# A change to a kernel

A Trainium2 kernel in raw Bass. Each change is traced through the code before it is run; then its result is given, and at the end why.

## The inputs

From the reference program:

~~~python
kernel_name = 'mk_decoder_postln_d2_seqx_r4_0580c3'
~~~

The reference program's inputs, by name, type and shape:

~~~text
x: float32 [8, 112, 256]
ctx_768: float32 [8, 375, 192]
L0_attn_Wqkv: float32 [256, 768]
L0_attn_bqkv: float32 [768]
L0_attn_Wout: float32 [256, 256]
L0_attn_bout: float32 [256]
L0_attn_omega: float32 [16, 64]
L0_xattn_Wq: float32 [256, 256]
L0_xattn_bq: float32 [256]
L0_xattn_Wk: float32 [192, 256]
L0_xattn_bk: float32 [256]
L0_xattn_Wv: float32 [192, 256]
L0_xattn_bv: float32 [256]
L0_xattn_W1: float32 [256, 512]
L0_xattn_b1: float32 [512]
L0_xattn_W2: float32 [512, 256]
L0_xattn_b2: float32 [256]
L0_ffn_router_w: float32 [8, 256]
L0_ffn_wg: float32 [8, 256, 1024]
L0_ffn_wu: float32 [8, 256, 1024]
L0_ffn_wd: float32 [8, 1024, 256]
L1_attn_Wq: float32 [256, 256]
L1_attn_Wk: float32 [256, 256]
L1_attn_Wv: float32 [1024, 256]
L1_attn_Wo: float32 [256, 1024]
L1_attn_g_weight: float32 [64]
L1_xattn_w_q: float32 [256, 1024]
L1_xattn_w_k: float32 [192, 1024]
L1_xattn_w_v: float32 [192, 1024]
L1_xattn_w_out: float32 [1024, 256]
L1_xattn_b_out: float32 [256]
L1_ffn_n1_w: float32 [256]
L1_ffn_n2_w: float32 [256]
L1_ffn_wq: float32 [256, 256]
L1_ffn_wk: float32 [256, 256]
L1_ffn_wv: float32 [256, 256]
L1_ffn_wo: float32 [256, 256]
L1_ffn_qn_w: float32 [16]
L1_ffn_kn_w: float32 [16]
L1_ffn_gate_w: float32 [4, 256]
L1_ffn_e0_up: float32 [512, 256]
L1_ffn_e0_down: float32 [256, 512]
L1_ffn_e1_w1: float32 [512, 256]
L1_ffn_e1_w2: float32 [512, 256]
L1_ffn_e1_down: float32 [256, 512]
L1_ffn_e2_l1: float32 [512, 256]
L1_ffn_e2_l2: float32 [512, 512]
L1_ffn_e2_l3: float32 [512, 512]
L1_ffn_e2_l4: float32 [256, 512]
L1_ffn_e3_down: float32 [256, 256]
L1_ffn_e3_up: float32 [512, 256]
L1_ffn_e3_out: float32 [256, 512]
~~~

## The kernel

This version passes the check below. Parts that the changes do not touch are left out, as marked.

~~~python
# ... lines 1 to 3 stand in the diff
from concourse import mybir
F32 = mybir.dt.float32
BF16 = mybir.dt.bfloat16
F16 = mybir.dt.float16
U32 = mybir.dt.uint32
I32 = mybir.dt.int32
ALU = mybir.AluOpType
ACT = mybir.ActivationFunctionType
X = mybir.AxisListType.X
P = 128
B, N, D = 8, 112, 256
T_ = B * N
KC = D // P
S, DC = 375, 192
SCH = 125
NCH = S // SCH
H, DH = 16, 16
DHW = 64
HW = H * DHW
# ... lines 23 to 25 left out
HP = H // 2
# ... lines 27 to 35 left out
WSCALE = 64.0
MSCALE = 256.0
KB = 1024
FMAX = float(np.finfo(np.float32).max)
PARTS = ((0, 0), (0, 1), (1, 0))
CTX_PRODUCTS = ((0, 0), (0, 1), (2, 0), (1, 2), (1, 3))
CH = dict(bq0=0, bk0=2, bq1=4, bk1=6, b1=8, g3=12, n1=13, n2=15, qn=17, kn=18,
          bv1=19)
class Results:
    def __init__(self, sem, by=1):
        self.sem, self.by, self.names, self.value, self.count = sem, by, [], {}, 0
    def plan(self, name):
        self.names.append(name)
        if name is not None:
            assert name not in self.value, name
            self.value[name] = len(self.names) * self.by
    def up(self, *name):
        assert self.names[self.count] == (name or None), (self.names[self.count], name)
        self.count += 1
        return self.sem, self.by
# ... lines 56 to 59 left out
    def planned(self):
        return self.sem, len(self.names) * self.by
class Waits:
    def __init__(self, engine):
        self.engine, self.seen = engine, {}
    def wait_ge(self, *marks):
        for sem, value in marks:
            if value > self.seen.get(sem.name, 0):
                self.seen[sem.name] = value
                self.engine.wait_ge(sem, value)
class Ring:
    def __init__(self, buffers):
        self.buffers, self.freed, self.by_key = buffers, [()] * len(buffers), {}
        self.turn = list(range(len(buffers)))
    def take(self, key, *freed):
        i = next(i for i in self.turn if all(name in r.value for r, name in self.freed[i]))
        self.turn.remove(i)
        self.turn.append(i)
        self.by_key[key] = (i, self.freed[i])
        self.freed[i] = freed
    def __getitem__(self, key):
        return self.buffers[self.by_key[key][0]]
    def free(self, key):
        return [results[name] for results, name in self.by_key[key][1]]
class Region:
    def __init__(self, nc, base, size):
        self.nc, self.base, self.size, self.at = nc, base, size, 0
    def tensor(self, name, shape, dtype=F32):
        size = int(np.prod(shape[1:])) * mybir.dt.size(dtype)
        size += -size % 32
        assert self.at + size <= self.size, (name, self.at, size, self.size)
        t = self.nc.alloc_sbuf_tensor_at(name, list(shape), dtype, offset=self.base + self.at)
        self.at += size
        return t
    def restart(self, at=0):
        self.at = at
def cols(b):
    return slice(b * N, (b + 1) * N)
def heads_of(ap, d):
    return ap.rearrange("p (h d) -> p h d", d=d)
# ... lines 100 to 102 left out
def build(nc, ctx, a, out):
    TE, SC, VE, GP, SY = nc.tensor, nc.scalar, nc.vector, nc.gpsimd, nc.sync
    pe, act, dve, pool, sp = (Waits(e) for e in (TE, SC, VE, GP, SY))
    def results(name, by=1):
        return Results(ctx.enter_context(nc.semaphore(name)), by)
    T, A, V, G = (results(n) for n in ("tensor_done", "scalar_done", "vector_done", "gpsimd_done"))
    engines = dict(T=T, A=A, V=V, G=G)
    plans, placed, rings, steps = [], set(), {}, {}
# ... lines 111 to 119 left out
    def step(what, marks="", bank=None, freed="", cost=0.0):
        steps[what] = (parse(marks), bank, parse(freed), cost)
    def place(unit):
        what, *at = unit
        marks, bank, freed, cost = steps[what]
        for result, name in marks:
            result.plan((name, *at) if name else None)
        if bank:
            rings[bank.replace("#", str(at[0])) if "#" in bank else bank].take(unit, *((r, (n, *at)) for r, n in freed))
        plans[-1].append(unit)
        placed.add(unit)
        spent[0] += cost
    hurry = [False]
    def weave(*streams):
        live, passed = list(streams), 0
        while live:
            for stream in list(live):
                units = next(stream, "end")
                passed = 0 if units else passed + 1
                hurry[0] = passed >= len(live)
                assert passed <= 3 * len(live), "every stream waits for another"
                if units == "end":
                    live.remove(stream)
                    continue
                for unit in units or ():
                    place(unit)
    def until(*units):
        while any(u not in placed for u in units):
            yield None
# ... lines 149 to 153 left out
    def follow(work, items):
        for i in items:
            yield from work(i)
    def follow2(work, items):
        for i in items:
            yield from work(*i)
# ... lines 160 to 166 left out
    START = -(-nc.sbuf_base // 32) * 32
    ARENA = (nc.sbuf_usable_end - START) // 32 * 32
    ctx.enter_context(nc.sbuf_tensor("arena", [P, ARENA], mybir.dt.uint8))
    keep_kb, wts_kb, ring_kb = 36.75, 51, 48
    keep = Region(nc, START, keep_kb * KB)
    wts = Region(nc, START + int(keep_kb * KB), wts_kb * KB)
    ringm = Region(nc, START + int((keep_kb + wts_kb) * KB), ring_kb * KB)
    work = Region(nc, START + int((keep_kb + wts_kb + ring_kb) * KB),
                  ARENA - int((keep_kb + wts_kb + ring_kb) * KB))
# ... lines 176 to 182 left out
    ctx_raw = keep.tensor("ctx_raw", [P, 2, S])
    ctx16 = [keep.tensor(f"ctx16_{i}", [P, 3, S], F16) for i in range(3)]
# ... lines 185 to 190 left out
    before = keep.tensor("before", [N, N])
# ... lines 192 to 205 left out
    class Group:
        def __init__(self, name):
            self.sem, self.count, self.things = ctx.enter_context(nc.semaphore(name)), 0, []
        def load(self, region, name, shape):
            t = region.tensor("w_" + name, shape)
            self.things.append((t, a[name]))
            return t
        def fill(self, name, t):
            self.things.append((t, a[name]))
        @property
        def ready(self):
            return self.sem, 16 * len(self.things)
        def start(self):
            for t, src in self.things:
                SY.dma_start(t[:], src).then_inc(self.sem, 16)
# ... lines 221 to 248 left out
    Wv3 = g_w3.load(wts, "Wv3", [P, KC, HW])
    Wo3 = g_w3.load(wts, "Wo3", [P, HW // P, D])
    early = Region(nc, wts.base + keys_at, 20 * KB)
    s1_kd = [early.tensor(f"s1_kd{i}", [P, HP, S], F16) for i in range(3)]
# ... lines 253 to 262 stand in the diff
        for i, (left, right) in enumerate(pairs):
            last = i == len(pairs) - 1
            ins = TE.matmul(bank, left, right, start=i == 0, stop=last)
            if last and mark:
                ins.then_inc(*mark)
    def split_ctx_weights_scalar(w16, raw, name):
        SC.activation(w16[:, 0::2, :], raw[:], ACT.Copy, scale=WSCALE).then_inc(*A.up(name))
    def split_ctx_weights_vector(w16, raw, name):
        VE.scalar_tensor_tensor(w16[:, 1, :], raw[:, 0, :], WSCALE, w16[:, 0, :],
                                ALU.mult, ALU.subtract).then_inc(*V.up())
        VE.scalar_tensor_tensor(w16[0:64, 3, :], raw[0:64, 1, :], WSCALE, w16[0:64, 2, :],
                                ALU.mult, ALU.subtract).then_inc(*V.up())
        VE.memset(w16[64:128, 3, :], 0.0).then_inc(*V.up(name))
    def x_tok_at(s, b):
        return V["x", s, b] if s >= 0 else g_const.ready
# ... lines 278 to 283 stand in the diff
    step("xTe", "A xT")
# ... lines 285 to 308 left out
    def keys_stage(b):
        return 0 if b < 3 else 1
    def tensor_keys(s, b, c, unit):
        ring = rings[f"misc{s}"]
        pe.wait_ge(V["wkv1",], G["ctx", b], *ring.free(unit))
        mm(ring[unit][:, 0:S], [(Wkv1_16[:, w, c * P:(c + 1) * P], ctx16[b % 3][:, t, :])
                                for t, w in CTX_PRODUCTS], T.up("k1", s, b, c))
    def scalar_keys(s, b, c, unit):
# ... lines 317 to 319 left out
        SC.activation(s1_kf[c][:], rings[f"misc{s}"][unit][:, 0:S], ACT.Identity,
                      scale=1 / WSCALE, bias=ch("bk1", c)).then_inc(*A.up("k1", s, b, c))
# ... lines 322 to 325 left out
        VE.tensor_copy(s1_k16[:, c, 0, :], s1_kf[c][:]).then_inc(*V.up("k1", s, b, c))
# ... lines 327 to 367 left out
    def vector_add(s, b, lo, base, base_at, y):
        dve.wait_ge(T["out", s, b], base_at)
        VE.tensor_tensor(res[:, b, lo:], base[:, b, lo:], y, ALU.add).then_inc(*V.up("nadd", s, b))
# ... lines 371 to 379 left out
    def vector_ends(what, at):
        if what == "k1":
            vector_keys(*at)
        if what == "norm":
            s, b = at
            dve.wait_ge(G["pow", s, b])
            VE.tensor_scalar(x_tok[:, b, :], res[:, b, :], meanvar[:, b, 0:1], rstd[:, b, :],
                             ALU.subtract, ALU.mult).then_inc(*V.up("x", s, b))
# ... lines 388 to 391 left out
    def gpsimd_ends(what, at):
        if what == "k1":
            gpsimd_keys(*at)
        elif what == "bias":
            s, b = at
            t, group = bias_of[s]
            pool.wait_ge(group.ready, x_tok_at(s - 1, b))
            GP.tensor_tensor(res[:, b, :], x_tok[:, b, :], t[:], ALU.add).then_inc(*G.up("bias", s, b))
        elif what == "ctx":
# ... lines 401 to 407 stand in the diff
            pool.wait_ge(G.so_far())
            GP.tensor_tensor(t[:, 2, :], ctx_raw[:, 0, :], t[:, 0, :], ALU.subtract).then_inc(*G.up())
            pool.wait_ge(G.so_far())
            GP.tensor_tensor(t[64:128, 1, :], ctx_raw[64:128, 1, :], t[64:128, 1, :],
                             ALU.subtract).then_inc(*G.up("ctx", i))
            pool.wait_ge(G.so_far())
    def sync_ends(what, at):
        if what in ("kput", "kget"):
            sync_keys(what, *at)
        elif what == "ctx":
# ... lines 418 to 428 stand in the diff
    q_feat = [work.tensor(f"q_feat{i}", [P, H // 2, HALF]) for i in range(2)]
# ... lines 430 to 477 left out
    place(("start",))
    for i in range(SLOTS // HC):
# ... lines 480 to 486 stand in the diff
    def tensor_s0():
        for unit in plans[0]:
            what, *at = unit
            if what == "qk0":
                hf, kind, c = at
                ring = rings["proj0"]
                pe.wait_ge(g_w0.ready, g_x.ready, *ring.free(unit))
# ... lines 494 to 553 left out
        for unit in plans[0]:
# ... lines 555 to 591 left out
        for unit in plans[0]:
# ... lines 593 to 691 left out
    rings.update(s1=Ring([psum[:, 0:2, :]]), t1=Ring([psum[:, 2:4, :]]), o1=banks(4, 1),
                 misc1=banks(5, 3), pT1=Ring(s1_pT))
# ... lines 694 to 714 left out
    def s1_keys(b):
        yield from until(("ctx", b))
        yield from text_keys(1, b)
    def s1_values(b):
        if b >= 2:
# ... lines 720 to 727 stand in the diff
            yield [("q1", b, c)]
        yield [("qput", b)]
# ... lines 730 to 804 left out
        SC.activation(hi, src, ACT.Copy, scale=WSCALE).then_inc(*A.up("hi", e, j, half))
# ... lines 806 to 812 left out
        for unit in plans[1]:
# ... lines 814 to 897 left out
    def scalar_s1():
        fence(act, 1)
        for unit in plans[1]:
# ... lines 901 to 922 left out
            elif what == "st1":
                n, = at
                act.wait_ge(T["st1", n], *rings["pT1"].free(n))
                SC.activation(rings["pT1"][n], rings["t1"][unit][0:SCH, :, 0:NCH * N], ACT.Exp,
                              scale=0.25).then_inc(*A.up("exp1", n))
# ... lines 928 to 957 left out
        for unit in plans[1]:
# ... lines 959 to 1012 left out
    raw = [work.tensor("raw_" + n, [P, k, w]) for n, k, w in MATS]
# ... lines 1014 to 1041 left out
    rings.update(mx2=banks(0, 8), silu2=Ring(silu))
# ... lines 1043 to 1050 left out
    step("einT", "T einT", "mx2", "V elo", 350)
    step("einS", "A ehi, V elo")
    step("up", "T up, A silu, V gate", "mx2", "V gate", 700)
    step("hid", "A hid, V hid")
# ... lines 1055 to 1066 stand in the diff
    for k in range(2):
        for b in range(B):
            for hf in range(2):
                place(("cntmm2", k, b, hf))
            for hf in range(2):
# ... lines 1072 to 1081 stand in the diff
        yield [("ein", e)]
        L_in[e % 2].plan(("ein", e))
# ... lines 1084 to 1106 left out
    def s2_split(e):
        for j in range(3):
            if e >= 2:
                yield from until(("up", e - 2, FT - 1) if j < 2 else ("down1", e - 2))
            yield from split_units(e, j)
# ... lines 1112 to 1117 stand in the diff
    def tensor_s2():
        fence(pe, 2)
        ring = rings["mx2"]
        for unit in plans[2]:
            what, *at = unit
            if what == "logits2":
                pe.wait_ge(g_w2.ready, x_ch_at(1, B - 2), x_ch_at(1, B - 1))
                for b in range(B):
# ... lines 1126 to 1131 stand in the diff
                i = ring.by_key[unit][0]
                for t in range(B):
# ... lines 1134 to 1168 left out
    def scalar_s2():
        fence(act, 2)
# ... lines 1171 to 1177 stand in the diff
                x, = at
                act.wait_ge(T["turn2", x])
                dst = partT[:] if x == 0 else pickT[:, x - 1, :, :].rearrange("p b n -> p (b n)")
                SC.activation(dst, psum16[:, ring.by_key[unit][0], 0:T_],
                              ACT.Copy).then_inc(*A.up("turn2", x))
# ... lines 1183 to 1191 left out
            elif what == "einS":
# ... lines 1193 to 1196 left out
                SC.activation(e_inT[e % 2][:, 0],
                              ring[("einT", e)][:, 0:KC * CAP].rearrange("p (c s) -> p c s", c=KC),
                              ACT.Copy).then_inc(*A.up("ehi", e))
            elif what == "up":
# ... lines 1201 to 1203 left out
                SC.activation(s[:, f % 2, :], ring[unit][:, 0:CAP], ACT.Silu,
                              scale=1 / WSCALE).then_inc(*A.up("silu", e, f))
            elif what == "hid":
# ... lines 1207 to 1210 left out
                SC.activation(hid0[e % 2][:, 0, f:f + 2, :], rings["silu2"][(e, f)],
                              ACT.Copy).then_inc(*A.up("hid", e, f))
            elif what == "split":
                scalar_split(*at)
    def vector_s2():
        fence(dve, 2)
        ring = rings["mx2"]
        junk_at, turn = [(T.sem, 0)] * 3, 0
# ... lines 1219 to 1225 stand in the diff
                VE.memset(cnt[:], 0.0).then_inc(*V.up())
                dve.wait_ge(T["lg2",])
                VE.tensor_reduce(mx, lg, X, ALU.max).then_inc(*V.up())
                dve.wait_ge(V.so_far())
                VE.tensor_tensor(logit[:], lg, wide(mx), ALU.subtract).then_inc(*V.up("lgs2"))
# ... lines 1231 to 1337 left out
            elif what == "hid":
                e, f = at
                dve.wait_ge(A["hid", e, f])
                VE.tensor_tensor(hid0[e % 2][:, 1, f:f + 2, :], rings["silu2"][(e, f)],
                                 hid0[e % 2][:, 0, f:f + 2, :], ALU.subtract).then_inc(*V.up("hid", e, f))
            elif what == "down1":
# ... lines 1344 to 1348 left out
                VE.tensor_scalar(e_out[i][:].rearrange("p t d -> p (t d)"), ring[("down0", e)][0:HC, :],
                                 1 / WSCALE, None, ALU.mult).then_inc(*V.up("eo", e))
# ... lines 1351 to 1362 left out
    def sync_s2():
        fence(sp, 2)
        g_w3.start()
        for j, (n, _, _) in enumerate(MATS):
            SY.dma_start(raw[j][:], a[n][1]).then_inc(*L_exp[j].up("expert", 1, j))
        for what, *at in plans[2]:
            if what == "load":
# ... lines 1370 to 1380 stand in the diff
    s3_q = [work.tensor(f"s3_q{i}", [P, KC, HPT, 2, N]) for i in range(2)]
    s3_k = [work.tensor(f"s3_k{i}", [P, KC, 2, N]) for i in range(2)]
    s3_v = [work.tensor(f"s3_v{i}", [N, 2, HW], F16) for i in range(2)]
    s3_a16 = [work.tensor(f"s3_a16_{i}", [N, 2, 4, N], F16)[:] for i in range(3)]
    s3_a = [work.tensor(f"s3_a{i}", [N, 4, N])[:] for i in range(3)]
    s3_y = [work.tensor(f"s3_y{i}", [N, HW]) for i in range(2)]
    s3_y2 = [work.tensor(f"s3_y2_{i}", [N, HW // 2]) for i in range(2)]
    s3_yT = [work.tensor(f"s3_yT{i}", [P, HW // P, N]) for i in range(2)]
    s3_ms = [work.tensor(f"s3_ms{i}", [N, H]) for i in range(2)]
# ... lines 1390 to 1400 stand in the diff
    bias_of[4] = (bout4, g_w4)
    NG = 7
    got = [spent_w.tensor(f"got{i}", [N, 2, D]) for i in range(NG)]
    L_get = [results(f"dma_get{i}", 16) for i in range(NG)]
    rings.update(misc3=banks(0, 4), y3=banks(4, 4), a3=Ring(s3_a), a316=Ring(s3_a16))
# ... lines 1406 to 1412 left out
    step("y3", "T y3", cost=900)
    step("sq3", "A y2, V ms")
    step("rms3", "V rms, G rms")
# ... lines 1416 to 1422 stand in the diff
        yield [("combine", 2, b)]
        if b + 2 < B:
            place(("get", b + 2))
# ... lines 1426 to 1450 left out
    def s3_out(b):
# ... lines 1452 to 1460 left out
        yield from rest(REST)
# ... lines 1462 to 1470 stand in the diff
    place(("get", 0))
    place(("get", 1))
    place(("wo3",))
    weave(*(follow(s3_combine, range(j, B, 4)) for j in range(4)),
# ... lines 1475 to 1477 left out
    def tensor_s3():
        fence(pe, 3)
        for unit in plans[3]:
            what, *at = unit
            if what == "qk3":
                b, c = at
                bank = rings["misc3"][unit]
                pe.wait_ge(g_w3.ready, x_ch_at(2, b), x_ch_at(2, b + 1), *rings["misc3"].free(unit))
# ... lines 1486 to 1528 left out
    def scalar_s3():
        fence(act, 3)
        for unit in plans[3]:
            what, *at = unit
            if what == "qk3":
                b, c = at
                act.wait_ge(V["q3", b, c])
                SC.activation(s3_k[b // 2 % 2][:, c].rearrange("p b n -> p (b n)"),
                              rings["misc3"][unit][:, 2 * N:4 * N], ACT.Copy).then_inc(*A.up("k3", b, c))
            elif what == "v3":
                b, c = at
                if b >= 2:
                    act.wait_ge(T["y3", b - 2, 3])
                act.wait_ge(T["v3", b, c])
                SC.activation(s3_v[b % 2][:, 0, c * 512:(c + 1) * 512], rings["misc3"][unit][0:N, :],
                              ACT.Copy).then_inc(*A.up("v3", b, c))
            elif what == "s3":
# ... lines 1546 to 1551 left out
                SC.activation(q16[:, 0], q, ACT.Copy).then_inc(*A.up("hi3", b, g))
            elif what == "sq3":
                b, j = at
                act.wait_ge(T["y3", b, 2 * j + 1])
# ... lines 1556 to 1559 left out
            elif what == "yT3e":
                b, t0 = at
                act.wait_ge(T["yT3", b, t0])
                bank = rings["misc3"][("yT3", b, t0)]
                SC.activation(s3_yT[b % 2][:, t0:t0 + 4, :],
# ... lines 1565 to 1574 stand in the diff
        fence(dve, 3)
        for unit in plans[3]:
# ... lines 1577 to 1588 left out
            elif what == "qk3":
                b, c = at
                if b >= 4:
                    dve.wait_ge(T["y3", b - 3, 3])
                dve.wait_ge(T["qk3", b, c], g_const.ready)
# ... lines 1594 to 1598 left out
            elif what == "v3":
# ... lines 1600 to 1602 left out
                VE.scalar_tensor_tensor(s3_v[b % 2][:, 1, part_], rings["misc3"][unit][0:N, :], 1.0,
                                        s3_v[b % 2][:, 0, part_], ALU.mult,
                                        ALU.subtract).then_inc(*V.up("v3", b, c))
            elif what == "s3":
# ... lines 1607 to 1612 left out
                VE.tensor_tensor(q16[:, 1], q, q16[:, 0], ALU.subtract).then_inc(*V.up("lo3", b, g))
# ... lines 1614 to 1623 left out
            elif what == "scale3":
# ... lines 1625 to 1629 left out
                VE.tensor_tensor(heads_of(s3_y[i][:, j * 512:(j + 1) * 512], DHW),
                                 heads_of(rings["y3"][(b, j)][0:N, :], DHW),
                                 s3_rms[i][:, j * 8:(j + 1) * 8].unsqueeze(2).to_broadcast([N, 8, DHW]),
                                 ALU.mult).then_inc(*V.up("scaled", b, j))
            elif what == "out":
# ... lines 1635 to 1648 stand in the diff
        fence(pool, 3)
        pool.wait_ge(L_eout[0]["eout", E0 - 2], L_eout[1]["eout", E0 - 1])
        for what, *at in plans[3]:
# ... lines 1652 to 1660 left out
            elif what == "wo3":
                pool.wait_ge(g_w3.ready)
# ... lines 1663 to 1669 left out
                                 ALU.pow).then_inc(*G.up("rms", b))
            else:
                gpsimd_ends(what, at)
    def sync_s3():
        fence(sp, 3)
        g_w4.start()
    stage()
    work.restart()
    wts.restart()
    ffn_w = {}
    late = Region(nc, ringm.base + 40 * KB, 8 * KB)
# ... lines 1681 to 1684 left out
    for name, shape in (("e0_up", [P, KC, HID]), ("e1_w1", [P, KC, HID]), ("e1_w2", [P, KC, HID]),
                        ("e2_l1", [P, KC, HID]), ("e2_l2", [P, HT, HID]), ("e2_l3", [P, HT, HID]),
                        ("e3_down", [P, KC, D]), ("e3_up", [P, KC, HID]), ("e0_down", [P, HT, KEPT]),
                        ("e1_down", [P, HT, KEPT]), ("e2_l4", [P, HT, KEPT]),
                        ("e3_out", [P, HT, KEPT])):
# ... lines 1690 to 1696 stand in the diff
    s4_sum = [work.tensor(f"s4_sum{i}", [N, H]) for i in range(2)]
    TO_T, TO_O = 2, 3
    rings.update(s4=banks(0, 3), t4=banks(3, 2), o4=banks(5, 1), misc4=banks(6, 2),
                 p4=Ring(s4_p), pT4=Ring(s4_pT))
    step("sc4", "T sc4, V maxa4, V maxb4, A expa4, A expb4", cost=500)
    step("trA4", "T tr4, A pT4", "t4", "A pT4", 320)
    step("trV4", "T tr4, V pT4", "t4", "V pT4", 320)
    step("nm4", "V +1, V nma4, V nmb4")
# ... lines 1705 to 1732 stand in the diff
            if n < B * HP and p == 0:
                yield from until(("k4", b, HW // P - 1), ("q4", b - b % 2, HW // P - 1))
            t, o = n - TO_T, n - TO_O
            if 0 <= t < B * HP:
                for h, what in ((2 * t, "trA4"), (2 * t + 1, "trV4")):
                    rings["pT4"].take(h, (T, ("av4", t)))
                    place((what, h))
            if o > 0 and o % 4 == 0:
                place(("oT4", (o - 1) // HP, (o - 1) % HP // 4))
            if 0 < n <= B * HP:
                place(("nm4", n - 1))
            if n < B * HP:
                for j, name in enumerate(("expa4", "expb4")):
                    rings["s4"].take((n, j), (A, (name, n)))
                    rings["p4"].take(2 * n + j, (T, ("tr4", 2 * n + j)))
# ... lines 1748 to 1754 stand in the diff
        yield from until(("oT4", b, 1))
# ... lines 1756 to 1762 stand in the diff
        fence(pe, 4)
        for unit in plans[4]:
# ... lines 1765 to 1780 stand in the diff
                mm(rings["misc4"][unit][:, 0:2 * N],
                   [(Wq4[:, k, t * P:(t + 1) * P], x_ch[:, k, b * N:(b + 2) * N])
                    for k in range(KC)], T.up("q4", b, t))
            elif what == "sc4":
# ... lines 1785 to 1787 left out
                pe.wait_ge(V["k4", b, HW // P - 1], V["q4", b - b % 2, HW // P - 1],
# ... lines 1789 to 1795 left out
            elif what in ("trA4", "trV4"):
# ... lines 1797 to 1799 left out
                for c in range(NCH):
                    ins = TE.transpose(rings["t4"][unit][0:SCH, c * N:(c + 1) * N],
                                       p[:, c * SCH:(c + 1) * SCH], ident[0:N, 0:N])
                ins.then_inc(*T.up("tr4", h))
# ... lines 1804 to 1816 stand in the diff
            elif what == "out":
                s, b = at
                pe.wait_ge(A["oT4", b, 1], *rings["misc4"].free(unit))
# ... lines 1820 to 1823 left out
    def scalar_s4():
        fence(act, 4)
        for unit in plans[4]:
            what, *at = unit
            if what == "k4":
                b, t = at
                if b >= 2:
                    act.wait_ge(T["sc4", (b - 1) * HP - 1])
# ... lines 1832 to 1844 stand in the diff
                    act.wait_ge(T["sc4", (b - 2) * HP - 1])
                act.wait_ge(T["q4", b, t])
                SC.activation(s4_q[b // 2 % 2][:, t, 0, :], rings["misc4"][unit][:, 0:2 * N], ACT.Copy,
                              scale=DHW ** -0.5).then_inc(*A.up("q4", b, t))
            elif what == "trA4":
                h, = at
                act.wait_ge(T["tr4", h], *rings["pT4"].free(h))
                SC.activation(rings["pT4"][h], rings["t4"][unit][0:SCH, 0:NCH * N],
                              ACT.Copy).then_inc(*A.up("pT4", h))
# ... lines 1854 to 1862 left out
            elif what == "oT4":
# ... lines 1864 to 1866 left out
                act.wait_ge(T["av4", b * HP + 4 * q + 3])
                SC.activation(s4_attT[:, 4 * q:4 * q + 4, :],
                              rings["o4"][2 * b + q][:, 0:4 * N].rearrange("p (t n) -> p t n", n=N),
                              ACT.Copy).then_inc(*A.up("oT4", b, q))
            else:
                scalar_ends(what, at, unit)
    def vector_s4():
        fence(dve, 4)
        for unit in plans[4]:
# ... lines 1876 to 1879 left out
                VE.scalar_tensor_tensor(s4_k[b % 2][:, t, 1, :], rings["misc4"][unit][:, 0:S], 1 / WSCALE,
                                        s4_k[b % 2][:, t, 0, :], ALU.mult,
                                        ALU.subtract).then_inc(*V.up("k4", b, t))
# ... lines 1883 to 1886 left out
                VE.scalar_tensor_tensor(q[:, t, 1, :], rings["misc4"][unit][:, 0:2 * N], DHW ** -0.5,
                                        q[:, t, 0, :], ALU.mult, ALU.subtract).then_inc(*V.up("q4", b, t))
            elif what == "trV4":
                h, = at
                dve.wait_ge(T["tr4", h], *rings["pT4"].free(h))
                VE.tensor_copy(rings["pT4"][h],
                               rings["t4"][unit][0:SCH, 0:NCH * N]).then_inc(*V.up("pT4", h))
# ... lines 1894 to 1923 left out
    def sync_s4():
        fence(sp, 4)
# ... lines 1926 to 1932 stand in the diff
    xf = work.tensor("xf", [P, KC, T_])
    xf16 = ringm.tensor("xf16", [P, 2, KC, T_], F16)
# ... lines 1935 to 1951 left out
    rings.update(misc5=banks(0, 6), o5=banks(6, 2), sc5=Ring(sc5), pT5=Ring(pT5))
# ... lines 1953 to 1973 left out
    w16 = {}
    def split5(region, name):
        w16[name] = region.tensor(name + "_16", [P, 2] + list(ffn_w[name].shape[1:]), F16)
# ... lines 1977 to 2036 left out
        ring = rings["misc5"]
        for unit in plans[5]:
# ... lines 2039 to 2102 left out
    def scalar_split5(name):
        act.wait_ge(g_w5b.ready)
        SC.activation(w16[name][:, 0], ffn_w[name][:], ACT.Copy,
                      scale=WSCALE).then_inc(*A.up("w5", name))
# ... lines 2107 to 2110 left out
    def scalar_s5():
        fence(act, 5)
        ring = rings["misc5"]
        for unit in plans[5]:
# ... lines 2115 to 2122 left out
            elif what == "hT5e":
                act.wait_ge(T["hT5", b])
                for c in range(KC):
                    SC.activation(hT[b % 4][:, c, :], ring[("hT5", b)][:, c * N:(c + 1) * N], ACT.Copy,
                                  scale=ch("n1", c)).then_inc(*(A.up("hT5", b) if c else A.up()))
# ... lines 2128 to 2159 left out
            elif what == "xfT5e":
                act.wait_ge(T["xfT5", b])
                for c in range(KC):
                    SC.activation(xf[:, c, cols(b)], ring[("xfT5", b)][:, c * N:(c + 1) * N], ACT.Copy,
                                  scale=ch("n2", c)).then_inc(*(A.up("xf5", b) if c else A.up()))
# ... lines 2165 to 2171 left out
        ring = rings["misc5"]
        for unit in plans[5]:
# ... lines 2174 to 2292 left out
    rings.update(up6=banks(0, 4), misc6=banks(4, 4), hidden=Ring(hidden), raw5=Ring(raw5))
# ... lines 2294 to 2310 left out
        to = NEXT[name]
# ... lines 2312 to 2385 left out
        for unit in plans[6]:
# ... lines 2387 to 2419 left out
    def scalar_s6():
        fence(act, 6)
        for unit in plans[6]:
# ... lines 2423 to 2426 left out
            elif what == "ly":
                name, hf, f = at
                raw_, dst = rings["raw5"][name, hf, f], rings["hidden"][name, hf]
# ... lines 2430 to 2432 left out
                SC.activation(raw_, rings["up6"][unit][:, 0:HALF], ACT.Gelu,
                              scale=1 / WSCALE).then_inc(*A.up("gelu", *at))
                act.wait_ge(A["gelu", *at])
                SC.activation(dst[:, 0, f, :], raw_, ACT.Copy).then_inc(*A.up("lh", *at))
            elif what == "gt":
                hf, f = at
                raw_, dst = rings["raw5"]["e1", hf, f], rings["hidden"]["e1", hf]
# ... lines 2440 to 2442 left out
                SC.activation(raw_, rings["up6"][unit][:, 0:HALF], ACT.Silu,
                              scale=1 / WSCALE).then_inc(*A.up("silu6", *at))
# ... lines 2445 to 2448 left out
    def vector_s6():
# ... lines 2450 to 2488 left out
        for unit in plans[6]:
# ... lines 2490 to 2507 left out
            elif what == "gt":
                hf, f = at
                raw_ = rings["raw5"]["e1", hf, f]
# ... lines 2511 to 2531 left out
            elif what == "finx":
                b, = at
                dve.wait_ge(G["fpow", b])
                VE.tensor_scalar(res[:, b, :], x_tok[:, b, :], meanvar[:, b, 0:1], rstd[:, b, :],
                                 ALU.subtract, ALU.mult).then_inc(*V.up("fx", b))
            elif what == "split5":
                vector_split5(*at)
    def gpsimd_s6():
        fence(pool, 6)
        for unit in plans[6]:
            what, *at = unit
            if what == "ly":
                name, hf, f = at
                raw_, dst = rings["raw5"][name, hf, f], rings["hidden"][name, hf]
                pool.wait_ge(A["lh", *at])
                GP.tensor_tensor(dst[:, 1, f, :], raw_, dst[:, 0, f, :],
                                 ALU.subtract).then_inc(*G.up("ll", *at))
            elif what == "gt":
                hf, f = at
                raw_, dst = rings["raw5"]["e1", hf, f], rings["hidden"]["e1", hf]
                pool.wait_ge(A["gh", *at])
                GP.tensor_tensor(dst[:, 1, f, :], raw_, dst[:, 0, f, :],
                                 ALU.subtract).then_inc(*G.up("gl", *at))
# ... lines 2555 to 2559 left out
    def sync_s6():
        for what, *at in plans[6]:
            if what == "finx":
                b, = at
                sp.wait_ge(V["fx", b])
                SY.dma_start(out[b], res[:, b, :]).then_inc(*L_out.up("out", b))
# ... lines 2566 to 2571 stand in the diff
                sp.wait_ge(V["q1", b, KC - 1], A["q1", b, KC - 1])
                SY.dma_start(qx[b // 2, :, :, :].rearrange("(c p) t n -> p c t n", p=P),
                             s1_q16[b // 2 % 2][:]).then_inc(*L_qx.up("qx", b))
            elif what == "qget":
                b, = at
                sp.wait_ge(L_qx["qx", b])
                if b >= 4:
                    sp.wait_ge(T["st1", (b - 2) * HP - 1])
# ... lines 2580 to 2586 left out
            elif what == "mput":
                b, = at
                sp.wait_ge(A["mT1", b])
# ... lines 2590 to 2631 left out
    a["ctxT"] = c(ctx_tiles(i["ctx_768"].transpose(2, 0, 1)).transpose(2, 0, 1, 3))
# ... lines 2633 to 2656 left out
    a["Wk4"] = ctx_tiles(i["L1_xattn_w_k"])
    a["Wv4"] = ctx_tiles(i["L1_xattn_w_v"])
# ... lines 2659 to 2693 left out
~~~

## The check

Each version is built for the chip and then run in the instruction-level simulator with its race detector on. The run must end, and the outputs must be finite and agree with the reference within bounds. A version can fail by a data race, a semaphore race, a deadlock, NaN or inf, wrong values, a read of memory that it has not written, or a refusal by the build. The simulator fills memory that was never written with NaN and refuses most reads of bytes that still belong to an earlier tile. The race detector takes semaphore waits and drains, with what follows from them, as order. Queue order serves between TensorE's matmuls and transposes, except in the row-tile case below; on another engine it does not order a compute instruction's write after an earlier compute instruction's read, whatever the distance. It also counts as data races, when nothing orders them, two engines on one PSUM bank and 32-partition quadrant, reads included; two matmuls from different row tiles of one tiling mode into one bank and quadrant; and two Pool instructions in which different Q7 cores both read or both write the same 16 partitions, the cores being counted from each operand's start partition. A wait on an engine's compute instruction covers its earlier compute instructions. Most reads of SBUF or PSUM bytes last written under another tensor's name are refused, padding included.

## Change 1, to the kernel above

~~~diff
--- before.py
+++ after.py
@@ -1,3 +1,4 @@
+import itertools
 from contextlib import ExitStack
 import numpy as np
 import concourse.bass as bass
@@ -253,10 +254,23 @@
     s1_kf = [work.tensor(f"s1_kf{i}", [P, S]) for i in range(2)]
     s1_k16 = work.tensor("s1_k16", [P, KC, 2, S], F16)
     later = work.at
+    spent_w = Region(nc, wts.base, 30 * KB)
+    g_wv4 = Group("dma_wv4")
+    Wv4 = g_wv4.load(spent_w, "Wv4", [P, 2, HW])
+    spent_w.restart(11 * KB)
+    Wv4_16 = spent_w.tensor("Wv4_16", [P, 4, HW], F16)
+    s2_v = [Region(nc, wts.base + at * KB, 4 * KB).tensor(f"s2_v{at}", [SCH, HW])
+            for at in (0, 4, 19, 23)]
+    vx = nc.dram_tensor("values4", [B, NCH, SCH, HW], F32)
+    L_vput = [results(f"dma_v_put{i}", 16) for i in range(4)]
+    L_vget = [results(f"dma_v_get{i}", 16) for i in range(3)]
     kx = nc.dram_tensor("k_halves", [B, D, 2, S], F16)
     L_kx = results("dma_k_put", 16)
     L_kd = [results(f"dma_k_get{i}", 16) for i in range(3)]
     L_ctx, L_zero, L_put, L_out = (results("dma_" + n, 16) for n in ("ctx", "zero", "put", "result"))
+    L_cput = [results(f"dma_ctx_put{i}", 16) for i in range(3)]
+    L_cget = [results(f"dma_ctx_get{i}", 16) for i in range(3)]
+    cx = nc.dram_tensor("text_halves", [B, P, 3 * S], F16)
     L_in = [results(f"dma_e_in{i}", 16) for i in range(2)]
     L_eout = [results(f"dma_e_out{i}", 16) for i in range(2)]
     def mm(bank, pairs, mark=None):
@@ -278,6 +292,15 @@
     def x_ch_at(s, b):
         return A["xT", s, b] if s >= 0 else g_x.ready
     step("ctx", "G +3, G ctx")
+    step("cput")
+    step("cget")
+    def place_ctx(i):
+        if i >= 3 * B:
+            return
+        for what in ("ctx", "cput") if i < B else ("cget",):
+            place((what, i))
+    def ctx_at(i):
+        return G["ctx", i] if i < B else L_cget[i % 3]["cget", i]
     step("bias", "G bias")
     step("norm", "V x")
     step("xT", "T xT", "misc#", "A xT", cost=250)
@@ -401,7 +424,7 @@
             i, = at
             t = ctx16[i % 3]
             if i >= 3:
-                pool.wait_ge(*ctx_spent(i - 3))
+                pool.wait_ge(*ctx_spent(i - 3), L_cput[i % 3]["cput", i - 3])
             pool.wait_ge(L_ctx["ctx", i])
             GP.tensor_copy(t[:, 0, :], ctx_raw[:, 0, :]).then_inc(*G.up())
             GP.tensor_copy(t[:, 1, :], ctx_raw[:, 1, :]).then_inc(*G.up())
@@ -418,11 +441,29 @@
             i, = at
             if i:
                 sp.wait_ge(G["ctx", i - 1])
-            SY.dma_start(ctx_raw[:], a["ctxT"][i % B]).then_inc(*L_ctx.up("ctx", i))
+            SY.dma_start(ctx_raw[:], a["ctxT"][i]).then_inc(*L_ctx.up("ctx", i))
+        elif what == "cput":
+            i, = at
+            sp.wait_ge(G["ctx", i])
+            SY.dma_start(cx[i, :, :], ctx16[i % 3][:].rearrange("p t n -> p (t n)")).then_inc(
+                *L_cput[i % 3].up("cput", i))
+        elif what == "cget":
+            i, = at
+            sp.wait_ge(*ctx_spent(i - 3), L_cput[i % B % 3]["cput", i % B])
+            if i - 3 < B:
+                sp.wait_ge(L_cput[i % 3]["cput", i - 3])
+            SY.dma_start(ctx16[i % 3][:].rearrange("p t n -> p (t n)"), cx[i % B, :, :]).then_inc(
+                *L_cget[i % 3].up("cget", i))
     def ctx_spent(i):
-        return (T["v1", i, NCH - 1], T["k1", keys_stage(i), i, KC - 1]) if i < B else (T["v4", i - B, 1, NCH - 1], T["k4", i - B, HW // P - 1])
-    for i in range(2 * B):
-        L_ctx.plan(("ctx", i))
+        if i < B:
+            return T["v1", i, NCH - 1], T["k1", keys_stage(i), i, KC - 1]
+        return (T["v4", i - B, 1, NCH - 1],) if i < 2 * B else (T["k4", i - 2 * B, HW // P - 1],)
+    for i in range(3 * B):
+        if i < B:
+            L_ctx.plan(("ctx", i))
+            L_cput[i % 3].plan(("cput", i))
+        else:
+            L_cget[i % 3].plan(("cget", i))
     stage()
     q_f = work.tensor("q_f", [P, 4, HALF])
     k_f = [work.tensor(f"k_f{i}", [P, 4, HALF]) for i in range(2)]
@@ -480,7 +521,7 @@
         L_zero.plan(("zero", i))
     place(("zero",))
     for i in range(3):
-        place(("ctx", i))
+        place_ctx(i)
     weave(follow(s0_features, (0, 1)), follow(s0_batch, range(0, B, 2)),
           follow(s0_batch, range(1, B, 2)), s0_keys())
     end_stage()
@@ -720,8 +761,7 @@
             yield from until(("av1", (b - 1) * 4 - 1))
         for c in range(NCH):
             yield [("v1", b, c)]
-        if b + 3 < 2 * B:
-            place(("ctx", b + 3))
+        place_ctx(b + 3)
         place(("bias", 1, b))
     def s1_queries(b):
         for c in range(KC):
@@ -1055,12 +1095,30 @@
     step("down0", "", "mx2", "V eo", 2600)
     step("down1", "T down, V eo", cost=2600)
     step("load")
+    step("wv4", "A wv4, V +2, V wv4")
+    step("v4", "T v4, A v4", "mx2", "A v4", 1070)
+    step("vput")
+    rings["v2"] = Ring(s2_v)
+    value_units = iter([(b, j, c) for b in range(B) for c in range(NCH) for j in range(2)])
+    def values(count):
+        for b, j, c in itertools.islice(value_units, count):
+            if j == 0:
+                m = b * NCH + c
+                rings["v2"].take((b, c))
+                L_vput[m % 4].plan(("vput", b, c))
+            place(("v4", b, j, c))
+            if j:
+                place(("vput", b, c))
+                if c == NCH - 1:
+                    place_ctx(B + b + 3)
     def count_passes(b, hf):
         cut = min(max(b - 4 * hf, 0), 4) * N
         out = [(lo, hi, op) for lo, hi, op in ((0, cut, ALU.is_ge), (cut, HALF, ALU.is_gt)) if hi > lo]
         first = len(count_passes(b, 0)) if hf else 0
         return [(*p, first + n) for n, p in enumerate(out)]
+    place(("wv4",))
     place(("logits2",))
+    values(8)
     place(("prob2",))
     for x in range(3):
         place(("turn2", x))
@@ -1072,10 +1130,12 @@
                 for _ in range(len(count_passes(b, hf)) + (b // 4 == hf) - 1):
                     V.plan(None)
                 place(("cnt2", k, b, hf))
+            values(1)
         place(("slot2", k))
         for b in range(B):
             L_put.plan(("put", k, b))
     place(("slots2",))
+    values(12)
     def s2_in(e):
         if e >= 2:
             yield from until(("einT", e - 2))
@@ -1112,6 +1172,7 @@
             if e + 1 < E0:
                 place(("load", e + 1, j))
     weave(*(follow(w, range(E0)) for w in (s2_down, s2_up, s2_in)), follow(s2_split, range(1, E0)))
+    values(None)
     end_stage()
     def wide(t):
         return t.unsqueeze(2).to_broadcast(R)
@@ -1126,6 +1187,13 @@
                     mm(ring[unit][0:N, b * E0:(b + 1) * E0],
                        [(x_ch[:, k, cols(b)], router[:, k, :]) for k in range(KC)],
                        T.up("lg2") if b == B - 1 else None)
+            elif what == "v4":
+                b, j, c = at
+                i = B + b
+                pe.wait_ge(V["wv4",], ctx_at(i), *ring.free(unit))
+                mm(ring[unit][0:SCH, :], [(ctx16[i % 3][:, t, c * SCH:(c + 1) * SCH],
+                                           Wv4_16[:, w, j * 512:(j + 1) * 512])
+                                          for t, w in CTX_PRODUCTS], T.up("v4", *at))
             elif what == "turn2":
                 x, = at
                 pe.wait_ge(V["parts2",], G["ident16",], *ring.free(unit))
@@ -1171,7 +1239,20 @@
         ring = rings["mx2"]
         for unit in plans[2]:
             what, *at = unit
-            if what == "prob2":
+            if what == "wv4":
+                act.wait_ge(g_wv4.ready)
+                split_ctx_weights_scalar(Wv4_16, Wv4, "wv4")
+            elif what == "v4":
+                b, j, c = at
+                m = b * NCH + c
+                if m >= 4:
+                    act.wait_ge(L_vput[m % 4]["vput", *divmod(m - 4, NCH)])
+                else:
+                    act.wait_ge(V["wv4",])
+                act.wait_ge(T["v4", *at])
+                SC.activation(rings["v2"][(b, c)][:, j * 512:(j + 1) * 512], ring[unit][0:SCH, :],
+                              ACT.Copy, scale=1 / WSCALE).then_inc(*A.up("v4", *at))
+            elif what == "prob2":
                 act.wait_ge(V["lgs2",])
                 SC.activation(prob[:], logit[:], ACT.Exp).then_inc(*A.up("exp2"))
             elif what == "turn2":
@@ -1219,7 +1300,10 @@
         mx, den, tsum = small[:, 0, :], small[:, 1, :], small[:, 2, :]
         for unit in plans[2]:
             what, *at = unit
-            if what == "logits2":
+            if what == "wv4":
+                dve.wait_ge(A["wv4",])
+                split_ctx_weights_vector(Wv4_16, Wv4, "wv4")
+            elif what == "logits2":
                 lg = ring[unit][0:N, 0:B * E0].rearrange("p (b e) -> p b e", e=E0)
                 VE.memset(part[:], 0.0).then_inc(*V.up())
                 VE.memset(pick16[:], 0.0).then_inc(*V.up())
@@ -1370,11 +1454,18 @@
                 e, j = at
                 sp.wait_ge(A["hi", e - 1, j, 1], V["lo", e - 1, j, 1])
                 SY.dma_start(raw[j][:], a[MATS[j][0]][e]).then_inc(*L_exp[j].up("expert", e, j))
+            elif what == "vput":
+                b, c = at
+                sp.wait_ge(A["v4", b, 1, c])
+                SY.dma_start(vx[b, c, :, :], rings["v2"][(b, c)][:]).then_inc(
+                    *L_vput[(b * NCH + c) % 4].up("vput", b, c))
             elif what == "down1":
                 e, = at
                 sp.wait_ge(V["eo", e])
                 SY.dma_start(eout[e * CAP:(e + 1) * CAP, :].rearrange("(t p) d -> p t d", p=HC),
                              e_out[e % 2][:]).then_inc(*L_eout[e % 2].up("eout", e))
+            else:
+                sync_ends(what, at)
     stage()
     work.restart()
     ringm.restart()
@@ -1390,11 +1481,9 @@
     s3_rms = [work.tensor(f"s3_rms{i}", [N, H]) for i in range(2)]
     g_w4 = Group("dma_w4")
     Wq4 = g_w4.load(ringm, "Wq4", [P, KC, HW])
-    spent_w = Region(nc, wts.base, 30 * KB)
+    spent_w.restart()
     Wk4 = g_w4.load(spent_w, "Wk4", [P, 2, HW])
-    Wv4 = g_w4.load(spent_w, "Wv4", [P, 2, HW])
     Wk4_16 = ringm.tensor("Wk4_16", [P, 4, HW], F16)
-    Wv4_16 = ringm.tensor("Wv4_16", [P, 4, HW], F16)
     Wo4 = g_w4.load(ringm, "Wo4", [P, HW // P, D])
     bout4 = g_w4.load(ringm, "bout4", [N, D])
     s4_attT = ringm.tensor("s4_attT", [P, HW // P, N])
@@ -1416,7 +1505,7 @@
     step("scale3", "V scaled")
     step("yT3", "T yT3", "misc3", "A yT3", 500)
     step("yT3e", "A yT3")
-    step("split4", "A w4, V +2, V w4")
+    step("split4", "A wk4, V +2, V wk4")
     def s3_combine(b):
         yield from until(("get", b))
         yield from rest(2 * REST)
@@ -1462,9 +1551,8 @@
         yield [("out", 3, b)]
         yield from norm_and_turn(3, b)
     def s3_split():
-        for j in range(2):
-            yield from until(("y3", j, 3))
-            yield [("split4", j)]
+        yield from until(("y3", 0, 3))
+        yield [("split4",)]
     for b in range(B):
         L_get[b % NG].plan(("got", b, 0))
         L_get[b % NG].plan(("got", b, 1))
@@ -1565,10 +1653,8 @@
                               bank[:, 0:4 * N].rearrange("p (t n) -> p t n", n=N),
                               ACT.Copy).then_inc(*A.up("yT3", b, t0))
             elif what == "split4":
-                j, = at
                 act.wait_ge(g_w4.ready)
-                SC.activation((Wk4_16, Wv4_16)[j][:, 0::2, :], (Wk4, Wv4)[j][:], ACT.Copy,
-                              scale=WSCALE).then_inc(*A.up("w4", j))
+                split_ctx_weights_scalar(Wk4_16, Wk4, "wk4")
             else:
                 scalar_ends(what, at, unit)
     def vector_s3():
@@ -1635,14 +1721,8 @@
                 s, b = at
                 vector_add(3, b, 0, x_tok, V["x", 2, b], rings["misc3"][unit][0:N, 0:D])
             elif what == "split4":
-                j, = at
-                w16, raw_ = ((Wk4_16, Wk4), (Wv4_16, Wv4))[j]
-                dve.wait_ge(A["w4", j])
-                VE.scalar_tensor_tensor(w16[:, 1, :], raw_[:, 0, :], WSCALE, w16[:, 0, :], ALU.mult,
-                                        ALU.subtract).then_inc(*V.up())
-                VE.scalar_tensor_tensor(w16[0:64, 3, :], raw_[0:64, 1, :], WSCALE, w16[0:64, 2, :],
-                                        ALU.mult, ALU.subtract).then_inc(*V.up())
-                VE.memset(w16[64:128, 3, :], 0.0).then_inc(*V.up("w4", j))
+                dve.wait_ge(A["wk4",])
+                split_ctx_weights_vector(Wk4_16, Wk4, "wk4")
             else:
                 vector_ends(what, at)
     def gpsimd_s3():
@@ -1690,7 +1770,7 @@
         ffn_w[name] = g_w5b.load(wts, name, shape)
     s4_q = [work.tensor(f"s4_q{i}", [P, HP, 2, 2 * N], F16) for i in range(2)]
     s4_k = [work.tensor(f"s4_k{i}", [P, HP, 2, S], F16) for i in range(2)]
-    s4_v = [work.tensor(f"s4_v{j}", [SCH, NCH, H // 2, DHW]) for j in range(2)]
+    s4_v = [work.tensor(f"s4_v{j}", [SCH, NCH, H // 2, DHW]) for j in range(3)]
     s4_p = [work.tensor(f"s4_p{i}", [N, S])[:] for i in range(6)]
     s4_pT = [work.tensor(f"s4_pT{i}", [SCH, NCH * N])[:] for i in range(4)]
     s4_max = [work.tensor(f"s4_max{i}", [N, H]) for i in range(2)]
@@ -1705,28 +1785,24 @@
     step("av4", "T av4", cost=700)
     step("oT4", "A oT4")
     step("k4", "T k4, A k4, V k4", "misc4", "V k4", 800)
-    step("v4", "T v4, A v4", "misc4", "A v4", 1070)
+    step("vget")
     step("q4", "T q4, A q4, V q4", "misc4", "V q4", 750)
     def s4_operands(b):
         if b >= 2:
             yield from until(("sc4", (b - 1) * HP - 1))
         for t in range(HW // P):
             yield [("k4", b, t)]
+        place_ctx(2 * B + b + 3)
         place(("bias", 4, b))
     def s4_queries(b):
         if b >= 4:
             yield from until(("sc4", (b - 2) * HP - 1))
         for t in range(0, HW // P, 2):
             yield [("q4", b, t), ("q4", b, t + 1)]
-    def s4_values(b, j):
-        if b:
-            yield from until(("av4", (b - 1) * HP + j * 4 + 3))
-        for c in range(NCH):
-            yield [("v4", b, j, c)]
-        if j:
-            yield from until(("k4", b, HW // P - 1))
-            if b + 3 < B:
-                place(("ctx", B + b + 3))
+    def s4_values(m):
+        if m >= 3:
+            yield from until(("av4", 4 * (m - 3) + 3))
+        yield [("vget", m)]
     def s4_heads():
         for n in range(B * HP + TO_O + 1):
             b, p = divmod(n, HP)
@@ -1748,7 +1824,7 @@
                 yield [("sc4", n)]
             if 0 <= o < B * HP:
                 if o % 4 == 0:
-                    yield from until(("v4", o // HP, o % HP // 4, NCH - 1))
+                    yield from until(("vget", o // 4))
                     rings["o4"].take(o // 4, (A, ("oT4", o // HP, o % HP // 4)))
                 yield [("av4", o)]
     def s4_out(b):
@@ -1756,7 +1832,9 @@
         yield from rest(REST)
         yield [("out", 4, b)]
         yield from norm_and_turn(4, b)
-    weave(s4_heads(), follow2(s4_values, [(b, j) for b in range(B) for j in range(2)]),
+    for m in range(2 * B):
+        L_vget[m % 3].plan(("vget", m))
+    weave(s4_heads(), follow(s4_values, range(2 * B)),
           follow(s4_out, range(B)), follow(s4_operands, range(B)), follow(s4_queries, range(0, B, 2)))
     end_stage()
     def tensor_s4():
@@ -1765,16 +1843,10 @@
             what, *at = unit
             if what == "k4":
                 b, t = at
-                pe.wait_ge(V["w4", 0], g_w4.ready, G["ctx", B + b], *rings["misc4"].free(unit))
+                pe.wait_ge(V["wk4",], ctx_at(2 * B + b), *rings["misc4"].free(unit))
                 mm(rings["misc4"][unit][:, 0:S],
-                   [(Wk4_16[:, w, t * P:(t + 1) * P], ctx16[(B + b) % 3][:, c, :])
+                   [(Wk4_16[:, w, t * P:(t + 1) * P], ctx16[(2 * B + b) % 3][:, c, :])
                     for c, w in CTX_PRODUCTS], T.up("k4", b, t))
-            elif what == "v4":
-                b, j, c = at
-                pe.wait_ge(V["w4", 1], G["ctx", B + b], *rings["misc4"].free(unit))
-                mm(rings["misc4"][unit][0:SCH, :],
-                   [(ctx16[(B + b) % 3][:, t, c * SCH:(c + 1) * SCH],
-                     Wv4_16[:, w, j * 512:(j + 1) * 512]) for t, w in CTX_PRODUCTS], T.up("v4", *at))
             elif what == "q4":
                 b, t = at
                 pe.wait_ge(x_ch_at(3, b), x_ch_at(3, b + 1), g_w4.ready, *rings["misc4"].free(unit))
@@ -1804,13 +1876,13 @@
             elif what == "av4":
                 n, = at
                 b, p = divmod(n, HP)
-                pe.wait_ge(A["pT4", 2 * n], V["pT4", 2 * n + 1], A["v4", b, p // 4, NCH - 1])
+                pe.wait_ge(A["pT4", 2 * n], V["pT4", 2 * n + 1], L_vget[n // 4 % 3]["vget", n // 4])
                 if p % 4 == 0:
                     pe.wait_ge(*rings["o4"].free(n // 4))
                 for c in range(NCH):
                     for j in range(2):
                         ins = TE.matmul(rings["o4"][n // 4][64 * j:64 * j + 64, p % 4 * N:(p % 4 + 1) * N],
-                                        s4_v[p // 4][:, c, 2 * (p % 4) + j, :],
+                                        s4_v[n // 4 % 3][:, c, 2 * (p % 4) + j, :],
                                         rings["pT4"][2 * n + j][:, c * N:(c + 1) * N],
                                         start=c == 0, stop=c == NCH - 1)
                 ins.then_inc(*T.up("av4", n))
@@ -1832,13 +1904,6 @@
                 act.wait_ge(T["k4", b, t])
                 SC.activation(s4_k[b % 2][:, t, 0, :], rings["misc4"][unit][:, 0:S], ACT.Copy,
                               scale=1 / WSCALE).then_inc(*A.up("k4", b, t))
-            elif what == "v4":
-                b, j, c = at
-                if b:
-                    act.wait_ge(T["av4", (b - 1) * HP + j * 4 + 3])
-                act.wait_ge(T["v4", *at])
-                SC.activation(s4_v[j][:, c, :, :], heads_of(rings["misc4"][unit][0:SCH, :], DHW),
-                              ACT.Copy, scale=1 / WSCALE).then_inc(*A.up("v4", *at))
             elif what == "q4":
                 b, t = at
                 if b >= 4:
@@ -1926,7 +1991,18 @@
         g_w5.start()
         g_w5b.start()
         for what, *at in plans[4]:
-            sync_ends(what, at)
+            if what == "vget":
+                m, = at
+                b, j = divmod(m, 2)
+                for c in range(NCH):
+                    sp.wait_ge(L_vput[(b * NCH + c) % 4]["vput", b, c])
+                if m >= 3:
+                    sp.wait_ge(T["av4", 4 * (m - 3) + 3])
+                SY.dma_start(s4_v[m % 3][:].rearrange("p c h d -> p c (h d)"),
+                             vx[b, :, :, j * 512:(j + 1) * 512].rearrange("c p n -> p c n")).then_inc(
+                                 *L_vget[m % 3].up("vget", m))
+            else:
+                sync_ends(what, at)
     stage()
     work.restart()
     ringm.restart()
@@ -2566,6 +2642,7 @@
         sp.wait_ge(L_out.planned())
     def sync_s1():
         fence(sp, 1)
+        g_wv4.start()
         for what, *at in plans[1]:
             if what == "qput":
                 b, = at
~~~

### Trace

1. Hunks in order.
- Import of `itertools`.
- `spent_w` now opens early: `Wv4`, `Wv4_16`, four `s2_v` slots, DRAM `values4` and `text_halves`, semaphores `L_vput`(4), `L_vget`(3), `L_cput`(3), `L_cget`(3).
- Steps `cput`/`cget`, `place_ctx`, `ctx_at`. The Pool `ctx` gains a `cput` wait.
- `sync_ends` gains `cput` and `cget`; `ctx_spent` becomes three-way.
- `place_ctx` is used in stages 0 and 1.
- Stage 2: `wv4`, `v4` on ring `mx2`, `vput`, `values(...)`, with PE, ACT, DVE and SP branches.
- Stage 3: `spent_w.restart()`, `Wk4` alone, `split4` once.
- Stage 4: `s4_v` has three buffers filled by `vget`; the `v4` branches go.
- `sync_s1` starts `g_wv4`.

2. Layout in `wts`. `Wv4` is [128,2,1024] fp32, 8 KiB at 0-8. `Wv4_16` is 4*1024*2 = 8 KiB at 11-19. Each `s2_v` is 4 KiB at 0-4, 4-8, 19-23, 23-27. Slots 0 and 1 lie on `Wv4`. For m<4 ACT runs `act.wait_ge(V["wv4",])`, and that mark follows both DVE reads and, through `dve.wait_ge(A["wv4",])`, the ACT read. What else occupies 0-27 KiB in stages 1 and 2 is in left-out lines 221 to 248, so nothing is concluded there.

3. Marks of `wv4`. `"A wv4, V +2, V wv4"` plans one A and three V. The helpers raise `A.up("wv4")`, two `V.up()`, and `V.up("wv4")`. Counts and key `("wv4",)` agree. `split4` with `wk4` has the same count, and `yield [("split4",)]` gives an empty `at`. The removed per-j branch carried waits on `V["w4", 0]`, replaced by `V["wk4",]`; that mark itself follows `g_w4.ready`.

4. Is `cx` written before it is read? `cput i` waits `G["ctx", i]` and copies all [128,3*375]; the Pool writes rows 0, 1 and 2 in full. `cget 8` waits `cput 0` on `L_cput[0]`, plus `ctx_spent(5)` and `cput 5` on `L_cput[2]` (8%3=2). `cget 10` waits `cput 2` on `L_cput[2]` and `cput 7` on `L_cput[1]` (10%3=1). `cget 11` waits `T["v4",0,1,2]`, the last reader of batch 0 since j runs inside c. `cget 19` waits `T["k4",0,7]`. `cget 23` reads `cx[7]`. The buffers match `ctx16[i%3]` in `v4` and in `k4` with (2B+b)%3.

5. Are all cgets placed? Stage 1 places i=3..10 (ctx 3..7, cget 8..10); `values` places 11..18; `s4_operands` 19..23, and b=5 gives 24, which returns. The L_cget plan order is ascending within each class, and cget i+3 follows the readers of i, so no two increments compete on one semaphore.

6. Could SP jam on `cput`? `cput b+3` waits `G["ctx",b+3]`, which waits v1 and k1 of b. `s1_values(b)` for b>=2 waits until `av1 (b-1)*4-1`, while k1 of b=3 needs only `ctx 3`, placed after v1 of b=0. The key stream's printed precondition is met well before, so no cycle appears in the printed lines.

7. The `v2` ring. Freed is empty, so the turn is m%4 with m=b*3+c. ACT for m>=4 waits `L_vput[m % 4]["vput", *divmod(m - 4, NCH)]`: m=4 waits (0,0), m=23 waits m=19, (6,1). `vput` waits `A["v4", b, 1, c]`, which covers j=0. Only one DMA per L_vput semaphore is in flight.

8. PSUM. `v4` takes one `mx2` bank of 512 fp32 and rows 0..124; five products accumulate with `start` on the first only. The next taker waits on `A v4`. This closes.

9. Stage 4. `vget m` takes b,j = divmod(m,2), waits three `vput` marks, and for m>=3 `T["av4", 4*(m-3)+3]`. `av4 n` reads `s4_v[n // 4 % 3]`: n=12 gives m=3, slot 0, freed by av4 3. Source `[c,p,512]` rearranged to p c n matches the destination [125,3,512].

10. Space in stage 4 `work`, bytes: s4_q 14336, s4_k 24000, s4_v 18432, s4_p 6*1504=9024, s4_pT 5376, max and sum 256; total 71424. With 208 KiB usable, `work` is 212992-139008 = 73984 if the base is 0. The exact base is not printed. The Trainium skill's SBUF page gives about 208 KiB usable per partition, so a fit is likely.

11. What becomes of the last vputs? Units number 48; `values(8)`, sixteen `values(1)` and `values(12)` place 36. `values(None)` places the last 12, m=18..23, after the weave. Slots: m=20 is 0, 21 is 1, 22 is 2, 23 is 3. ACT waits on L_vput reach only m=19. So vputs 20..23 have no waiter in stage 2; the next waits on their marks are in the `vget` of stage 4.

12. What writes those bytes next? `spent_w.restart()` puts `Wk4` at 0-8 KiB, over slots 0 and 1, and `sync_s3` does `fence(sp, 3)` then `g_w4.start()`. SP waits only `A["v4",...]` before issuing vputs 20 and 21; that marks ACT's write, not the DMA's read. The Trainium skill's DMA page says two DMAs are ordered only by a completion semaphore; the same queue does not do it. So the DMA write of `Wk4` is unordered against the DMA reads of slots 0 and 1.

13. Does the fence cover DMA semaphores? Its body is left out. `gpsimd_s3` follows its fence with `pool.wait_ge(L_eout[0]["eout", E0 - 2], L_eout[1]["eout", E0 - 1])`, a wait that would be needless if fences covered DMA completion. The printed `engines` dict holds only T, A, V and G. So the fence most likely counts engine marks alone.

14. A second place: `got` now covers 8-22 KiB, over slot 2 at 19-23 (m=22). Its fill waits on L_eout in the Pool, not on L_vput, so it has the same lack.

15. Weighing. Context reload, value ring and stage 4 reads close on their lines. The overwrite of `s2_v` slots 0 and 1 by `Wk4` while vputs 20 and 21 may still read is not closed by any printed wait. The forecast is a data race, subject to the unseen fence.

Verdict before the run: it fails with a data race (chance of passing: 30 in 100).

### Result

The version failed with a data race.

~~~text
RaceCondition: Single-core race (core 0)
WRITE(w_Wk4_211) without proper synchronization with prior op READ(s2_v0_106) that updates dma_v_put0 to 96, but this WRITE only waited on dma_v_put0 >= 80. Both are SDMA packets (numbered per (queue, engine) ring, over the whole run, in the order their producers registered them): prior is packets on HWDGE queue of SP (qSPDynamicHW) engines 0,1,2,3,4 (#219 on engine 0); current is packets on HWDGE queue of SP (qSPDynamicHW) engines 0,1,2,3,4,5,6,7,8,9,10,11,12,13,14,15 (#226 on engine 0): the two DMAs spray these bytes over their engines differently (or the simulator does not know which engine [cut]
Prior Instruction I-14683 :  SP DMACopy wait:S[scalar_done]>=432 out=[dt.float32@values4_set+2560000:[[1024, 125], [1, 1024]]] in=[dt.float32@s2_v0_106_set:[[1024, 125], [1, 1024]]] queue=qSPDynamicHW mode=Copy oob_is_err=True cce_op=AluOpType.bypass single_packet=False ant_dge_precooked=True  update:S[dma_v_put0]+=16
Current Instruction I-14695 :  SP DMACopy out=[dt.float32@w_Wk4_211_set:[[2048, 128], [1, 2048]]] in=[dt.float32@in_Wk4_set:[[2048, 128], [1, 2048]]] queue=qSPDynamicHW mode=Copy oob_is_err=True cce_op=AluOpType.bypass single_packet=False ant_dge_precooked=True  update:S[dma_w4]+=16
~~~

## Trying a fix

Step 12 found this fault. The prior READ is m=20's `vput` from `s2_v0`, raising `dma_v_put0` to 96; the current WRITE is the `Wk4` load, knowing only 80, from m=16. Step 14's `got` slip is mended too.

~~~diff
--- before.py
+++ after.py
@@ -1729,4 +1729,5 @@
         fence(pool, 3)
         pool.wait_ge(L_eout[0]["eout", E0 - 2], L_eout[1]["eout", E0 - 1])
+        pool.wait_ge(*(r.planned() for r in L_vput))
         for what, *at in plans[3]:
             if what == "get":
@@ -1753,4 +1754,5 @@
     def sync_s3():
         fence(sp, 3)
+        sp.wait_ge(*(r.planned() for r in L_vput))
         g_w4.start()
     stage()
~~~

Each `L_vput` semaphore has six planned puts, so both waits ask for 96, which is reached without any stage 3 work. They order the last reads of all four slots before `Wk4`, `got` and, through SP, the stage 4 weight loads. The lower waits before `vget` are then skipped as already seen. No space or count changes. The remaining risk is a second fault in stage 4, in left-out lines, so a pass is likely. Chance of passing: 85 in 100.

The patched version passed the check.

The run confirms the added order; the patched version was not run on a chip. The waits cure the fault and keep the change. No run tested the Pool line alone, and some `get` lines are left out, so it is only likely that the `got` fills needed that wait. That the stage 4 loads also needed the order rests on left-out layout. The overlap given up includes `Wk4` loading beside the last puts of slots 2 and 3, the loads of `Wq4`, `Wo4` and `bout4` beside any of the last puts, and the fills of `got0` to `got4`, which lie clear of all four slots.

## Why change 1 failed

By the Trainium skill's DMA page, nothing orders DMAs across engines; only the full completion increment shows that one has finished. Here the read uses five engines and the write sixteen. Before the change, no `s2_v` slots or vputs existed, so no DMA read of them was pending under `Wk4`. A chip is exposed: `values4` could receive `Wk4` bytes, which `vget` would later read.

The trace in hindsight. The forecast was right. Steps 11 and 12 decided it, and the message bears them out for slot 0; slot 1 has the same pattern but is not named.

One detail in step 3 is wrong, without effect on the forecast: the wait on `V["w4", 0]` stood in the tensor `k4` branch, while the removed per-j vector branch waited on `A["w4", j]` and raised `V["w4", j]`.

Step 12 puts its rule on DMA order too broadly: within one ring, a later packet's write does come after an earlier packet's read. Its conclusion stands, because the two DMAs are spread over their engines differently.

Step 13 argued from an omitted fence; the result shows that it did not supply the missing wait. Step 14's overlap holds by arithmetic: seven `got` buffers of 2 KiB after `Wk4` cover 8 to 22 KiB, against 19 to 23 for slot 2. The patched version adds a Pool wait there, but no run shows that race by itself. Step 10 assumed the base and step 2 left the other users of `wts` unseen; the patched version builds and passes with that layout unchanged.

To carry over. When a ring of DMA source buffers is reused by a later stage, check that each slot's last transfer, not just those the ring's own reuse waits cover, is known complete, as by its awaited full completion count, before the bytes are overwritten, unless each overwriting packet follows the read of its bytes on one ring.
